# A change to a kernel

A Trainium2 kernel in Tile. Each change is traced through the code before it is run; then its result is given, and at the end why.

## The inputs

The reference program's inputs, by name, type and shape:

~~~text
x: float32 [6250, 256]
src: int32 [200000]
dst: int32 [200000]
edge_attr_3: float32 [200000, 3]
L0_gnn_W: float32 [256, 256]
L0_gnn_a_src: float32 [8, 32]
L0_gnn_a_dst: float32 [8, 32]
L0_gnn_edge_W: float32 [256, 3]
L0_gnn_edge_b: float32 [256]
L0_gnn_bias: float32 [256]
L0_mix_Wq: float32 [256, 256]
L0_mix_bq: float32 [256]
L0_mix_Wk: float32 [256, 256]
L0_mix_bk: float32 [256]
L0_mix_Wv: float32 [256, 256]
L0_mix_bv: float32 [256]
L0_mix_Wo: float32 [256, 256]
L0_mix_bo: float32 [256]
L0_mix_W1: float32 [256, 1024]
L0_mix_b1: float32 [1024]
L0_mix_W2: float32 [1024, 256]
L0_mix_b2: float32 [256]
L0_mix_ln1_g: float32 [256]
L0_mix_ln1_b: float32 [256]
L0_mix_ln2_g: float32 [256]
L0_mix_ln2_b: float32 [256]
L0_ffn_W1: float32 [256, 1024]
L0_ffn_b1: float32 [1024]
L0_ffn_Wg: float32 [1024, 8]
L0_ffn_bg: float32 [8]
L0_ffn_Wd: float32 [8, 1024, 256]
L0_ffn_bd: float32 [8, 256]
~~~

## The kernel

This version passes the check below. Parts that the changes do not touch are left out, as marked.

~~~python
import numpy as np
import concourse.bass as bass
import concourse.tile as tile
from concourse import mybir
from concourse.bass import ds
F32 = mybir.dt.float32
FR = mybir.dt.float32r
F16 = mybir.dt.float16
BF = mybir.dt.bfloat16
I32 = mybir.dt.int32
AF = mybir.ActivationFunctionType
ALU = mybir.AluOpType
# ... lines 13 to 15 left out
D = 256
# ... lines 17 to 26 left out
SENT = N
BIG = 1.0e30
WG = tuple(int(np.ceil(11.1 * (g + 1) / NG)) + 2 for g in range(NG))
WMAX = max(WG)
WIN = 113
AOFF = WIN - 1
ADUM = 6400
AROWS = ADUM + 256
COMB = ((74, 98), (50, 74), (23, 50), (10, 23), (0, 10))
NB = len(COMB)
PAIRS = tuple(((0,) if p == 24 else (47 - 2 * p, 48 - 2 * p)) for p in range(25))
MB = ((0, 10), (10, 18), (18, 23), (23, 24), (24, 25))
MBG = tuple(g0 for g0, _ in COMB)
MROW = tuple(128 * PAIRS[p1 - 1][0] for _, p1 in MB)
ROUND = ((0, 12), (12, 25))
RT = tuple(sum(len(PAIRS[p]) for p in range(*r)) for r in ROUND)
REG = tuple(128 * (t + 1) for t in RT)
# ... lines 44 to 49 stand in the diff
def host_consts():
    p = np.arange(128)
    c = {}
    c["ident"] = np.eye(128, dtype=np.float32)
    c["hh"] = (p[:, None] % 8 == p[None, :] % 8).astype(np.float32)
    k = rows_of(np.arange(16))[:, None]
    c["blk16"] = (k == np.arange(16)[None, :]).astype(np.float32)
    m = np.arange(32)[None, None, None, :]
    c["sel"] = (m == 8 * np.arange(4)[None, None, :, None] + 4 * np.arange(2)[None, :, None, None] + (p // 32)[:, None, None, None]).astype(np.float32).reshape(128, 256)
    c["iota"] = np.broadcast_to(p.astype(np.float32), (128, 128)).copy()
    c["p64"] = (p % 64).astype(np.float32)[:, None]
    cp = np.arange(16)
    c["side"] = np.concatenate([cp[None, :] < k, cp[None, :] > k], 1).astype(np.float32)
    q = p % 32
    c["mhi"] = (((p < 36) & (p % 9 < 6)) | (p == 36)).astype(np.float32)[:, None]
    c["mlo"] = (((p < 36) & (p % 9 >= 6)) | (p == 37)).astype(np.float32)[:, None]
    c["byq"] = ((np.arange(4)[None, :] == (p // 9)[:, None]) | ((p == 36) | (p == 37))[:, None]).astype(np.float32)
    c["hm"] = (np.arange(8)[None, None, :] == (4 * np.arange(2)[None, :, None] + (p // 32)[:, None, None])).astype(np.float32).reshape(128, 16)
    c["hm4"] = (np.arange(4)[None, :] == (p // 32)[:, None]).astype(np.float32)
    c["tri"] = (p[:, None] < p[None, :]).astype(np.float32)
    c["low"] = (p[None, :] < p[:, None]).astype(np.float32)
# ... lines 71 to 76 stand in the diff
    off, cols = {}, []
    n = 0
    for k, v in c.items():
        off[k] = (n, n + v.shape[1])
        n += v.shape[1]
        cols.append(v)
    return off, np.ascontiguousarray(np.concatenate(cols, 1).astype(np.float32))
COFF, CONSTS = host_consts()
def host_layout(i):
    g = lambda k: np.ascontiguousarray(np.asarray(i[k]))
    a = {}
    x = g("x")
    a["x"] = np.concatenate([x, np.zeros((NP - N, D), x.dtype)], 0)
    src, dst = g("src"), g("dst")
    it = dst.dtype
    srcp = np.concatenate([src, np.zeros(NCP * 128 - E, it)])
    dstp = np.concatenate([dst, np.full(NCP * 128 + 128 - E, SENT, it)])
# ... lines 94 to 116 left out
    pm = np.zeros((128, NSUB), np.float32)
    wl = np.full((NCP,), WMAX - 1, np.float32)
    for j in range(NSUB):
        w = WG[j // 2]
        cf[: 8 * w, j] = np.repeat(first[8 * j:8 * j + 8], w)
        pm[:, j] = np.arange(128) % w + AOFF
# ... lines 123 to 129 left out
    for b, (g0, g1) in enumerate(COMB):
# ... lines 131 to 143 left out
    a["W"] = g("L0_gnn_W")
# ... lines 145 to 167 left out
    a["tokid"] = np.arange(NP, dtype=np.float32).reshape(NT, 128).T.copy()
# ... lines 169 to 172 left out
class Plan:
    LAT = dict(T=200, S=200, V=180, P=180, D=0)
# ... lines 175 to 180 left out
        self.slots = {n: 0 for names in kinds.values() for n in names}
# ... lines 182 to 184 left out
    def spawn(self, job, rank, at=0):
        self.n += 1
        self.jobs.append(dict(job=job, rank=(rank, self.n), base=at, top=at, want=None, dead=False))
    def step(self, j):
        while True:
# ... lines 190 to 212 left out
            elif k == "put":
                i = next(i for i, h in enumerate(j["held"]) if h[0] == r[1])
                self.slots[j["held"].pop(i)[1]] = j["last"]
                self.moved = True
            elif k == "give":
                i = next(i for i, h in enumerate(j["held"]) if h[0] == r[1])
                self.new.append(j["held"].pop(i))
            elif k == "take":
                i = next(i for i, h in enumerate(self.new) if h[0] == r[1])
# ... lines 222 to 233 left out
            elif k == "spawn":
                self.spawn(r[1], r[2], j["top"])
# ... lines 236 to 278 left out
class K:
    def __init__(self, ctx, nc, tc, A, out):
        self.ctx, self.nc, self.tc, self.A, self.out = ctx, nc, tc, A, out
        ec = ctx.enter_context
        self.cst = ec(tc.tile_pool(name="cst", bufs=1))
        self.ps = ec(tc.tile_pool(name="ps", bufs=1, space=bass.MemoryType.PSUM))
        self.dr = ec(tc.tile_pool(name="dr", bufs=1, space=bass.MemoryType.DRAM))
        self.plan = Plan(dict(zh=["zh0", "zh1"], aT=["aT0", "aT1"], nu=["nu"], sm=["s0", "s1", "s2"], d=["s1", "s2"], tl=["tl0", "tl1", "tl2"]))
    def c(self, name):
        lo, hi = COFF[name]
        return self.cs[:, lo:hi]
    def bank(self, name):
        return self.ps.tile([128, 512], F32, name=self.plan.got[name], bufs=1)
    def regs(self, src, engine, most, why):
        return self.nc.values_load_multi_w_load_instructions(src, engines=[engine], min_val=0, max_val=most, skip_runtime_bounds_check_because=why)[1]
    def split(self, src, hi, lo, n):
        yield "S", 50 + 0.84 * n
        self.nc.scalar.activation(hi, src, AF.Copy)
# ... lines 297 to 315 left out
    def first(self, wk):
        nc, A, cst, dr = self.nc, self.A, self.cst, self.dr
        V, S = nc.vector, nc.scalar
# ... lines 319 to 328 left out
        self.at = dr.tile([NGP, 36, 512], F32, name="at")
        self.grec = dr.tile([128, NGP, 56], I32, name="grec")
        self.reld = dr.tile([NCP * 128], F16, name="reld")
# ... lines 332 to 334 left out
        self.iow = cst.tile([128, WMAX, 2], F16, name="iow")
# ... lines 336 to 342 left out
        self.wdd = dr.tile([NEXP, 128, 4096], F16, name="wdd")
        self.reg = [dr.tile([NEXP * REG[r] + 128, XROW], F32, name=f"reg{r}") for r in range(len(ROUND))]
        self.jk = cst.tile([128, 256], F32, name="junk")
        self.sw, self.sh, self.yi = (cst.tile([128, 1], F32, name=k) for k in ("sw", "shd", "yi"))
    def p_weights(self, wk):
        nc, A = self.nc, self.A
        V, S, PE = nc.vector, nc.scalar, nc.tensor
        W = wk.tile([128, 2, D], F32, name="Wn", bufs=1)
# ... lines 351 to 353 left out
        nc.sync.dma_start(W, A["W"].rearrange("(j p) i -> p j i", p=128))
# ... lines 355 to 359 left out
        Wf = W.rearrange("p a b -> p (a b)")
# ... lines 361 to 390 left out
        for m in range(2):
# ... lines 392 to 394 left out
            for j in range(2):
                PE.matmul(pw[:, 0:8], W[:, j, 128 * m:128 * m + 128], ab[:, j], start=(j == 0), stop=(j == 1))
# ... lines 397 to 404 left out
    def p_stats(self, wk):
        nc, V = self.nc, self.nc.vector
        for b in range(7):
# ... lines 408 to 413 left out
            self.plan.spawn(self.p_batch(wk, b, x), b)
    def p_batch(self, wk, b, x):
# ... lines 416 to 425 left out
        sl = slice(7 * b, 7 * b + 7)
        yield from self.rstd(wk, self.rs[:, sl], st[:, :, 1], 7, "pr")
        yield "V", 80
        V.scalar_tensor_tensor(self.nmr[:, sl], st[:, :, 0], -1.0, self.rs[:, sl], op0=ALU.mult, op1=ALU.mult)
        for k in range(7):
            yield ("spawn", self.p_tile(wk, 7 * b + k, x[:, k, :]), 7 * b + k)
    def p_tile(self, wk, t, x):
        nc = self.nc
        V, S, PE = nc.vector, nc.scalar, nc.tensor
# ... lines 435 to 437 left out
        S.activation(xn, x, AF.Identity, bias=self.nmr[:, t:t + 1], scale=self.rs[:, t:t + 1])
# ... lines 439 to 441 left out
        for j in range(2):
            PE.transpose(pt[:, 128 * j:128 * j + 128], xn[:, 128 * j:128 * j + 128], self.c("ident"))
# ... lines 444 to 459 left out
        r16 = row.bitcast(F16)
# ... lines 461 to 466 left out
    def p_encoder(self, wk):
        nc, A = self.nc, self.A
        V, S = nc.vector, nc.scalar
# ... lines 470 to 477 left out
        eh = wk.tile([128, D], FR, name="eh", bufs=1)
        el = wk.tile([128, D], F32, name="el", bufs=1)
        yield "V", 340
        V.tensor_tensor(est, est, esa, op=ALU.add)
        yield from self.split(est, eh, el, 256)
        yield "V", 270
        V.tensor_scalar(el, el, self.c("mlo"), None, op0=ALU.mult)
        yield "V", 340
        V.scalar_tensor_tensor(est, eh.bitcast(F32), self.c("mhi"), el, op0=ALU.mult, op1=ALU.add)
        for q in range(4):
            yield "V", 270, "i"
            V.tensor_scalar(self.est[:, q], est, self.c("byq")[:, q:q + 1], None, op0=ALU.mult)
    def p_index(self, wk):
        nc, A = self.nc, self.A
        V, S, P = nc.vector, nc.scalar, nc.gpsimd
# ... lines 493 to 502 left out
        nc.scalar.dma_start(sbr, A["slS"].to_broadcast([128, NSUB]))
# ... lines 504 to 506 left out
        self.id16 = self.cst.tile([128, 128], F16, name="id16")
        yield "V", 100
        V.tensor_copy(self.id16, self.c("ident"))
# ... lines 510 to 513 left out
        V.tensor_copy(self.iow, self.c("iota")[:, 0:WMAX, None].to_broadcast([128, WMAX, 2]))
        V.tensor_tensor(self.rel2, sbr, cfs, op=ALU.subtract)
        V.tensor_tensor(self.rel2, self.rel2, pms, op=ALU.subtract)
        on2 = self.ones[0:96, 0:1].to_broadcast([96, 256])
# ... lines 518 to 528 left out
        for n, (a, b, lim) in enumerate(tests):
# ... lines 530 to 532 left out
        for n, (a, b, lim) in list(enumerate(tests))[1:]:
# ... lines 534 to 544 left out
    def p_block(self, wk, t):
        nc, A = self.nc, self.A
        V, S, P = nc.vector, nc.scalar, nc.gpsimd
# ... lines 548 to 560 left out
        dc = lambda n: self.dc[:, ROWC * n + t:ROWC * n + t + 1].to_broadcast([128, 128])
        g16 = lambda v: v.rearrange("p (g c) -> p g c", c=16)
        rq = wk.tile([128, 128], F16, name="m_rq", bufs=1)
# ... lines 564 to 566 left out
        rc = gr[:, :, 16:32].bitcast(F16).rearrange("p g (c z) -> p g c z", z=2)
# ... lines 568 to 570 left out
        S.activation(rc[:, :, :, 1], rc[:, :, :, 0], AF.Copy)
        eq = wk.tile([128, 2, 8, 16], F32, name="m_at", bufs=1)
        for n, o in ((0, 384), (1, 256)):
            yield "V", 200, "i"
            V.tensor_tensor(eq[:, n], g16(bk[:, o:o + 128]), bk[:, 512 + 8 * n:520 + 8 * n][:, :, None].to_broadcast([128, 8, 16]), op=ALU.is_equal)
        yield "V", 340
        V.tensor_tensor(eq, eq, self.c("side").rearrange("p (n c) -> p n c", n=2)[:, :, None, :].to_broadcast([128, 2, 8, 16]), op=ALU.mult)
# ... lines 578 to 602 left out
        for k, v in enumerate((ah, al, ah)):
            nc.scalar.dma_start(aq[3 * k:3 * k + 3], v.bitcast(F32))
        yield ("set", ("pb", t), 2500)
    def p_blocks(self, wk, ts):
        for t in ts:
            if t + 2 < ROWC:
                yield ("ev", ("pb", t + 2))
            yield ("spawn", self.p_block(wk, t), 1 + 0.1 * (ROWC - t))
# ... lines 611 to 623 left out
    def prologue(self, mx):
        self.dc = mx.tile([128, 6 * ROWC], I32, name="dc", bufs=1)
        self.bad = self.cst.tile([128, 20], F32, name="bad")
        with self.tc.tile_pool(name="su", bufs=2, side="right") as wk:
            self.first(wk)
            self.nc.scalar.dma_start(self.dc, self.A["dcols"])
            pl = self.plan
            pl.spawn(self.p_weights(wk), -1)
            pl.spawn(self.p_stats(wk), -2)
            pl.spawn(self.p_encoder(wk), 101)
            pl.spawn(self.p_index(wk), 102)
            pl.spawn(self.p_blocks(mx, (12, 11)), 100)
            pl.run()
    def edge_pools(self, wk, mx):
        self.wk = wk
# ... lines 639 to 641 left out
        z = mx.tile([128, 264], F32, name="m_x1", bufs=1)
        self.nc.vector.memset(z, 0.0)
        self.nc.scalar.dma_start(self.acc.rearrange("(p a) f -> p a f", p=128), z[:, None, :].to_broadcast([128, AROWS // 128, 264]))
        for t in self.at4:
            self.nc.vector.tensor_scalar(t, self.ones[:, 0:1].to_broadcast([128, 512]), self.c("one2"), None, op0=ALU.mult)
    def e_loads(self):
        nc, wk = self.nc, self.wk
        t3 = self.tab.bitcast(F16).rearrange("n (s f) -> s n f", s=2)[:, :, 0:256]
        for i in range(NG):
# ... lines 651 to 657 left out
            rb = wk.tile([128, 2048], F16, name="rb", bufs=2)
            mk = wk.tile([128, 386], BF, name="mk", bufs=3)
            hw = wk.tile([128, 4, 256], F16, name="hw", bufs=2)
            gi = self.gi[i]
            yield "D", 1800
            nc.sync.dma_start(rb, self.reld[g * 2048:g * 2048 + 2048][None, :].to_broadcast([128, 2048]))
            nc.sync.dma_start(at4[0:36].bitcast(F32), self.at[g])
            nc.sync.dma_start(mk, self.mrow[16 * g:16 * g + 16][:, None, :].to_broadcast([16, 8, 386]))
# ... lines 666 to 684 left out
        nc, wk = self.nc, self.wk
# ... lines 686 to 691 left out
                G = wk.tile([128, 8, TROW], F32, name="G", bufs=6)
# ... lines 693 to 698 left out
    def e_scores(self):
        for i in range(NG):
# ... lines 701 to 706 left out
            for q in range(4):
                for j in range(2):
# ... lines 709 to 712 left out
                    yield ("spawn", self.e_pair(i, q, j, n), i)
            yield ("spawn", self.e_softmax(i, list(range(n - 7, n + 1))), i + 0.9)
            self.plan.spawn(self.e_done(i, n), 0)
# ... lines 716 to 718 left out
    def e_pair(self, i, q, j, n):
        nc, wk = self.nc, self.wk
        V, S, PE = nc.vector, nc.scalar, nc.tensor
        at4, rb, mk, hw, _, _ = self.ld[i]
        if j == 0:
            oht = wk.tile([128, 512], F16, name="oht", bufs=2)
# ... lines 725 to 731 left out
        at = self.st[i]
# ... lines 733 to 738 left out
        S.activation(hs, hd, AF.Copy)
# ... lines 740 to 753 left out
    def e_softmax(self, i, prs):
        nc, wk = self.nc, self.wk
        g = NG - 1 - i
        V, S, PE = nc.vector, nc.scalar, nc.tensor
        mk, gi = self.ld[i][2], self.ld[i][4]
        rc = gi[:, 16:32].bitcast(F16).rearrange("p (c z) -> p c z", z=2)
        vm = gi[:, 32:48].bitcast(BF)
        W = WG[g]
        if i >= 2:
            yield ("ev", [("ag", i - 2, 0), ("ag", i - 2, 1)])
        msk = wk.tile([128, 16, W, 2], F16, name="msk", bufs=2)
        yield "V", 60 + 17.5 * W
        V.tensor_tensor(msk, self.iow[:, None, 0:W].to_broadcast([128, 16, W, 2]), rc[:, :, None, :].to_broadcast([128, 16, W, 2]), op=ALU.is_equal)
        yield ("ev", [("g", i, 0), ("g", i, 1)])
        sp = wk.tile([128, 2, 4, 4, 8], F16, name="sp", bufs=1)
        for s in range(2):
            gv = self.gt[i, s].bitcast(F16).rearrange("p (q c) (z f) -> p z q c f", c=4, z=2)[:, :, :, :, 256:264]
# ... lines 771 to 775 left out
        at = self.st.pop(i)
# ... lines 777 to 781 left out
        S.activation(a1, at[:, 0:128], AF.Copy)
# ... lines 783 to 793 left out
        V.tensor_tensor(tm, th[:, :, None].to_broadcast([128, 2, 16]), self.c("blk16")[:, None, :].to_broadcast([128, 2, 16]), op=ALU.mult)
# ... lines 795 to 802 left out
        yield ("put", "sm")
        f = wk.tile([128, 128], F32, name="f")
        yield "V", 263
        V.tensor_tensor_scan(f, mk[:, 0:128], aT, cc[:, 0:1], op0=ALU.add, op1=ALU.max)
        m = wk.tile([128, 128], F32, name="m")
        yield "V", 263
        V.tensor_tensor_scan(m[:, 127::-1], mk[:, 128:0:-1], f[:, 127::-1], cc[:, 1:2], op0=ALU.add, op1=ALU.max)
        d = wk.tile([128, 128], F32, name="f")
        yield "V", 202
        V.tensor_tensor(d, aT, m, op=ALU.subtract)
        yield "S", 100, "i"
        S.activation(self.mref[:, g, :], m[:, 0:128:127], AF.Copy)
        ex = wk.tile([128, 128], F32, name="ex")
        yield "S", 293, "", "e"
        S.activation(ex, d, AF.Exp, scale=self.invs)
        yield ("get", "sm")
# ... lines 819 to 827 stand in the diff
        if i >= 1:
            yield ("ev", [("ag", i - 1, 0), ("ag", i - 1, 1)])
        sh = wk.tile([128, 16, W, 8], F16, name="sh", bufs=1)
        sl = wk.tile([128, 16, W, 8], F16, name="sl", bufs=1)
        w5 = [128, 8, W, 4, 2]
        for s in (1, 0):
# ... lines 834 to 843 stand in the diff
        n = 8
        j = 2 * g + s
        G = self.gt[i, s].bitcast(F16)
        W = WG[g]
        KW = W * n
# ... lines 849 to 867 stand in the diff
            nu = self.ps.tile([128, 8, W, 4], F32, name="nu", bufs=1)
            yield "T", 605 + 25 * (W > 12), "i"
            for c in range(n):
                k = 8 * s + c
                for z, (o, w) in enumerate(((0, sh), (0, sl), (264, sh))):
                    PE.matmul(nu[:, c], G[:, c, o + 128 * h:o + 128 * h + 128], w[:, k, :, 4 * h:4 * h + 4], start=(z == 0), stop=(z == 2))
            yield "S", 200 + 26.8 * W
            for q in range(4):
                S.activation(ext[32 * q:32 * q + 32, h, :KW], nu[32 * q:32 * q + 32, :n, :, q].rearrange("p c w -> p (c w)"), AF.Copy)
            yield ("put", "nu")
        yield ("set", ("ag", i, s))
        yield ("get", "sm")
        pT = self.bank("sm")
# ... lines 881 to 887 stand in the diff
        yield ("put", "sm")
        yield ("get", "sm")
        pw = self.bank("sm")
        yield "T", 443
        PE.matmul(pw[0:WIN, 0:264], oh[:KW, 0:WIN], rw[:KW], start=True, stop=True)
        ws = wk.tile([128, 264], F32, name="ws")
        yield "S", 275
        S.activation(ws[0:WIN], pw[0:WIN, 0:264], AF.Copy)
        yield ("put", "sm")
        if s == 0 or i > 0:
            yield ("ev", ("st", i - 1 + (s == 0), 1 - s))
        yield "D", 1000
        nc.sync.dma_start(self.acc[ds(self.ld[i][5][s], WIN - 1), :], ws[0:WIN - 1])
        nc.sync.dma_start(self.fp[j:j + 1, :], ws[WIN - 1:WIN])
        yield ("set", ("st", i, s), 1500)
    def edges(self):
        pl = self.plan
        pl.spawn(self.e_index(), 0)
        pl.spawn(self.e_loads(), 0)
        pl.spawn(self.e_gather(), 0)
        pl.spawn(self.e_scores(), 0)
    def c_batch(self, wk, b):
        nc, A = self.nc, self.A
        V, S, PE, P = nc.vector, nc.scalar, nc.tensor, nc.gpsimd
        g0, g1 = COMB[b]
        ng = g1 - g0
        nb = 2 * ng
        yield ("ev", [("st", NG - 1 - g, s) for g in range(g0, g1) for s in range(2)])
        if b > 0:
            yield ("ev", ("cb", b - 1))
        ei = wk.tile([64, 4], I32, name="c_ei", bufs=1)
        er = wk.tile([64, 64], I32, name="c_er", bufs=1)
        TR = wk.tile([64, 264], F32, name="c_T", bufs=1)
# ... lines 921 to 924 left out
        nc.sync.dma_start(er[:nb], A["entR"][:, 64 * b:64 * b + 64].to_broadcast([nb, 64]))
# ... lines 926 to 944 left out
        for k, (col, dum) in enumerate(((1, float(ADUM + 255)), (0, float(ADUM)))):
# ... lines 946 to 964 left out
        V.tensor_tensor(dg[:nb, :, :nb], self.c("ident")[:nb, None, 0:nb].to_broadcast([nb, 8, nb]), c8[:nb, :, None].to_broadcast([nb, 8, nb]), op=ALU.mult)
# ... lines 966 to 972 left out
        V.tensor_tensor(dg[:nb, :, :nb], bcv, ea[:nb, None, :nb].to_broadcast([nb, 8, nb]), op=ALU.add)
# ... lines 974 to 977 left out
        V.tensor_tensor(rt[:nb], rt[:nb], M[:nb, None, :].to_broadcast([nb, 2, 8]), op=ALU.subtract)
# ... lines 979 to 984 left out
        for k, R in enumerate((TR, FR_)):
            yield "V", 450
            V.tensor_tensor(R[:nb, 0:256].rearrange("p (h e) -> p h e", h=8), R[:nb, 0:256].rearrange("p (h e) -> p h e", h=8), rt[:nb, k, :, None].to_broadcast([nb, 8, 32]), op=ALU.mult)
# ... lines 988 to 996 left out
        S.activation(ro[:nb], po[:nb, 0:264], AF.Copy)
# ... lines 998 to 1001 left out
    def m_weight(self, wk, src, hi, lo, n):
# ... lines 1003 to 1009 left out
        self.nc.scalar.activation(hi, st, AF.Copy)
        yield "V", 70 + 1.05 * n
        self.nc.vector.tensor_tensor(lo, st, hi.bitcast(F32), op=ALU.subtract)
    def m_prep(self, wk):
        nc, A, V, S, PE, P = self.nc, self.A, self.nc.vector, self.nc.scalar, self.nc.tensor, self.nc.gpsimd
# ... lines 1015 to 1017 left out
        for k, n in enumerate(("Wk", "Wv")):
# ... lines 1019 to 1021 left out
        self.brow = wk.tile([96, 512], FR, name="m_brow", bufs=1)
        yield "D", 600
        nc.sync.dma_start(br, A["brow"])
        yield ("set", "br", 2500)
        yield ("ev", "br")
        yield "V", 300
        V.tensor_tensor(br[64:96, 0:256], br[64:96, 0:256], br[64:96, 256:512], op=ALU.add)
        yield "S", 500
        S.activation(self.brow, br, AF.Copy)
        yield "V", 1700
        V.tensor_tensor(br, br, self.brow.bitcast(F32), op=ALU.subtract)
        V.tensor_scalar(br, br, self.c("r1")[0:96], None, op0=ALU.mult)
        V.scalar_tensor_tensor(self.brow, self.brow.bitcast(F32), self.c("r0")[0:96], br, op0=ALU.mult, op1=ALU.add)
        self.kvacc = wk.tile([128, 2, 129], F32, name="m_x1", bufs=1)
        vt = wk.tile([128, 2, 2, 129], F32, name="m_y2", bufs=1)
        self.vt = [vt[:, k] for k in range(2)]
        yield "V", 300
# ... lines 1039 to 1049 stand in the diff
        for m in range(2):
            yield "V", 300
            V.tensor_tensor(self.kvm[:, m, 0:128].rearrange("p (h e) -> p h e", h=4), self.kvacc[:, m, 0:128].rearrange("p (h e) -> p h e", h=4), h4[:, :, None].to_broadcast([128, 4, 32]), op=ALU.mult)
            V.tensor_scalar(self.kvm[:, m, 128:132], h4, self.kvacc[:, m, 128:129], None, op0=ALU.mult)
        wqo = wk.tile([128, 2, 2, 2, 256], FR, name="m_wqo", bufs=1)
        wq, wo = wqo[:, 0], wqo[:, 1]
        self.wq = [wq[:, s] for s in range(2)]
        self.wo = [wo[:, s] for s in range(2)]
        f = lambda w: w.rearrange("p a b -> p (a b)")
        yield from self.m_weight(wk, A["Wq"], f(wq[:, 0]), f(wq[:, 1]), 512)
        yield from self.m_weight(wk, A["Wo"], f(wo[:, 0]), f(wo[:, 1]), 512)
        self.w2 = wk.tile([128, 8, 256], F32, name="m_w2", bufs=1)
        self.b1 = wk.tile([128, 8], F32, name="m_b1", bufs=1)
        self.lnr = wk.tile([128, 4, 256], F32, name="m_lnr", bufs=1)
        lnc = wk.tile([128, 4], F32, name="m_lnc", bufs=1)
        stg = wk.tile([128, 2048], F32, name="big", bufs=1)
        yield "D", 3000
# ... lines 1067 to 1070 left out
        nc.sync.dma_start(self.lnr.rearrange("p a b -> p (a b)"), A["lnrow"].to_broadcast([128, 1024]))
        yield ("set", "ml", 4000)
        yield ("ev", "ml")
        yield "V", 340
        V.tensor_tensor(self.lnr[:, 2, :], self.lnr[:, 2, :], self.lnr[:, 3, :], op=ALU.add)
        self.w1 = [self.wb[:, s].rearrange("p (j f) -> p j f", j=2) for s in range(2)]
        for j in range(2):
            sj = stg[:, 1024 * j:1024 * j + 1024]
            yield "S", 1100
            S.activation(self.w1[0][:, j], sj, AF.Copy, scale=lnc[:, j:j + 1])
            yield "V", 1200
            V.scalar_tensor_tensor(self.w1[1][:, j], sj, lnc[:, j:j + 1], self.w1[0][:, j].bitcast(F32), op0=ALU.mult, op1=ALU.subtract)
        yield ("get", "d")
        d = self.bank("d")
        yield "T", 3500
        for m in range(8):
            for j in range(2):
                PE.matmul(d[:, m:m + 1], stg[:, 1024 * j + 128 * m:1024 * j + 128 * m + 128], lnc[:, 2 + j:3 + j], start=(j == 0), stop=(j == 1))
        yield "V", 80
# ... lines 1090 to 1100 stand in the diff
        nc = self.nc
        V, S, PE = nc.vector, nc.scalar, nc.tensor
        xa = wk.tile([128, 2, 2, 128], FR, name="m_xb", bufs=2)
        yield "D", 600
        nc.sync.dma_start(xa.rearrange("p a b c -> p (a b c)").bitcast(F32), self.xt[t])
        yield ("set", ("ax", t), 2500)
        yield ("ev", ("ax", t))
        yield ("get", "d")
        d = self.bank("d")
        yield "T", 1510
        PE.matmul(d, self.on2[0:2, 0:128], self.brow[0:2, :], start=True, stop=False)
        n = 0
        for j in range(2):
            for s, w in ((0, 0), (0, 1), (1, 0)):
                PE.matmul(d, xa[:, j, s, :], self.wkv[w][:, j, :], start=False, stop=(n == 5))
                n += 1
        r = wk.tile([128, 256], F32, name="m_r", bufs=2)
        yield "S", 275
        S.activation(r, d[:, 0:256], AF.Relu, scale=-1.0)
        yield "S", 310, "", "e"
        S.activation(r, r, AF.Exp, scale=-1.0)
        kp = wk.tile([128, 256], F32, name="m_qp", bufs=2)
        yield "V", 335
        V.scalar_tensor_tensor(kp, d[:, 0:256], 0.0, r, op0=ALU.max, op1=ALU.add)
        vt = self.vt[t % 2]
        yield "S", 275, "i"
        S.activation(vt[:, :, 0:128], d[:, 256:512].rearrange("p (m f) -> p m f", m=2), AF.Copy)
        yield ("put", "d")
        yield ("get", "d")
        d = self.bank("d")
        K = min(128, N - 128 * t)
        yield "T", 460
        for m in range(2):
            PE.matmul(d[:, 129 * m:129 * m + 129], kp[:K, 128 * m:128 * m + 128], vt[:K, m, :], start=True, stop=True)
        ka = self.kvacc.rearrange("p a b -> p (a b)")
        yield "V", 340
        V.tensor_tensor(ka, ka, d[:, 0:258], op=ALU.add)
        yield ("put", "d")
        yield ("set", ("a", t))
    def norm(self, wk, y, sm, nt, bits=False):
        V, S = self.nc.vector, self.nc.scalar
        jk = self.jk
        q = wk.tile([128, 6, 2], F32, name="n_q", bufs=4)
        a = lambda k: q[:, k, 0:nt]
        yield "V", 80
        V.tensor_scalar(a(0), sm[:, 0:nt], -1.0 / D, None, op0=ALU.mult)
        for t in range(nt):
            yield "S", 493
            S.activation(jk, y[:, t], AF.Square, bias=q[:, 0, t:t + 1], accum_out=q[:, 1, t:t + 1])
        yield "V", 80
        V.tensor_scalar(a(1), a(1), 1.0 / D, 1e-5, op0=ALU.mult, op1=ALU.add)
        if bits:
            i = lambda k: a(k).bitcast(I32)
            yield "V", 70
            V.tensor_single_scalar(i(2), i(1), 1, op=ALU.arith_shift_right)
# ... lines 1156 to 1162 stand in the diff
            yield "V", 70
            V.tensor_tensor(a(3), a(2), a(2), op=ALU.mult)
            yield "V", 70
            V.scalar_tensor_tensor(a(3), a(3), -0.5, a(1), op0=ALU.mult, op1=ALU.mult)
            yield "V", 70
            V.scalar_tensor_tensor(a(o), a(3), 1.5, a(2), op0=ALU.add, op1=ALU.mult)
        yield "V", 80
        V.tensor_tensor(a(5), a(4), a(0), op=ALU.mult)
        return q
    def m_loads(self, wk):
        for p in range(25):
            nt, t0 = len(PAIRS[p]), PAIRS[p][0]
            if p >= 2:
                yield ("ev", ("b1", p - 2))
            xb = wk.tile([128, 2, 512], FR, name="m_xb", bufs=2)
            yield "D", 600, "i"
            self.nc.sync.dma_start(xb[:, 0:nt].bitcast(F32), self.xt[t0:t0 + nt].rearrange("t p f -> p t f"))
            if p >= 2:
                yield ("ev", ("b", p - 2))
            x = wk.tile([128, 2, 256], F32, name="m_x", bufs=2)
            yield "D", 600, "i"
            self.nc.sync.dma_start(x[:, 0:nt], self.A["x"][128 * t0:128 * (t0 + nt)].rearrange("(t p) f -> p t f", p=128))
            self.bx[p] = xb, x
            yield ("set", ("bx", p), 2500)
    def m_b(self, wk, p):
        nc = self.nc
        V, S, PE, P = nc.vector, nc.scalar, nc.tensor, nc.gpsimd
# ... lines 1190 to 1216 left out
        for t in range(nt):
# ... lines 1218 to 1230 left out
            V.tensor_tensor(at.rearrange("p (m h e) -> p m h e", m=2, h=4), dv[:, :, 0:128].rearrange("p m (h e) -> p m h e", h=4), z[:, :, :, None].to_broadcast([128, 2, 4, 32]), op=ALU.mult)
# ... lines 1232 to 1235 left out
            for j in range(2):
                PE.transpose(d[:, 128 * j:128 * j + 128], at[:, 128 * j:128 * j + 128], self.c("ident"))
# ... lines 1238 to 1262 left out
        for j in range(2):
            for t in range(nt):
                PE.transpose(d[:, n * j + 128 * t:n * j + 128 * t + 128], y[:, t, 128 * j:128 * j + 128], self.c("ident"))
# ... lines 1266 to 1270 left out
        g2 = lambda k: self.lnr[:, k, None, :].to_broadcast([128, nt, 256])
# ... lines 1272 to 1326 left out
        nc, V, S = self.nc, self.nc.vector, self.nc.scalar
# ... lines 1328 to 1331 left out
        V.tensor_scalar(t, sq, 1e-30, None, op0=ALU.max)
        yield "S", 300, "", "e"
        S.activation(t, t, AF.Ln)
        S.activation(t, t, AF.Exp, scale=0.5)
        yield "V", 300
        V.tensor_single_scalar(b, t.bitcast(I32), 0x7F800000, op=ALU.bitwise_and)
        V.tensor_scalar(inv, b.bitcast(F32), 2.0 ** -13, None, op0=ALU.mult)
        V.reciprocal(s, inv)
        return inv
    def x_weights(self, wk):
        nc, A = self.nc, self.A
        V, S, PE = nc.vector, nc.scalar, nc.tensor
        sq = wk.tile([128, 26], F32, name="x_sq", bufs=1)
        b = wk.tile([128, 16], F32, name="x_b", bufs=1)
        yield "D", 600
        nc.sync.dma_start(b[:, 0:8], A["fb1"])
# ... lines 1348 to 1354 stand in the diff
            for j in range(2):
                yield "S", 1050, "i"
                S.activation(jk[:, 0:1024], stg[:, 1024 * j:1024 * j + 1024], AF.Square, accum_out=sq[:, 2 * e + j:2 * e + j + 1], scale=1.0 if e < 8 else 32.0)
        yield "V", 100
        V.scalar_tensor_tensor(b[:, 8:16], b[:, 0:8], 2.0, b[:, 0:8], op0=ALU.mult, op1=ALU.mult, accum_out=sq[:, 18:19])
        yield ("get", "d")
        d = self.bank("d")
        yield "T", 430
        PE.matmul(d[:, 0:19], self.ones, sq[:, 0:19], start=True, stop=True)
        t = wk.tile([128, 2], F32, name="x_t", bufs=1)
        yield "V", 300
        V.tensor_reduce(t[:, 0:1], d[:, 0:16], axis=AX.X, op=ALU.add)
        V.tensor_reduce(t[:, 1:2], d[:, 16:19], axis=AX.X, op=ALU.add)
        yield ("put", "d")
        wi = yield from self.pow2(wk, self.sw, t[:, 0:1], "x_pw")
        hi = yield from self.pow2(wk, self.sh, t[:, 1:2], "x_ph")
        yield "V", 80
        V.tensor_tensor(self.yi, wi, hi, op=ALU.mult)
# ... lines 1373 to 1379 stand in the diff
            for j in range(2):
                sl = slice(1024 * j, 1024 * j + 1024)
                yield "S", 1050, "i"
# ... lines 1383 to 1389 stand in the diff
        V.memset(zr[:, 0:XROW], 0.0)
        V.memset(zr[:, 1280:1281], 1.0e9)
# ... lines 1392 to 1398 stand in the diff
        nc, A = self.nc, self.A
# ... lines 1400 to 1405 stand in the diff
        fw = wk.tile([128, 2, 2048], FR, name="x_fw")
        stg = wk.tile([128, 2048], F32, name="x_H", bufs=2)
        self.fb1 = wk.tile([128, 8], F32, name="x_b1")
        self.fwg = wk.tile([128, 8, 32], F32, name="x_wg")
        self.fbg = wk.tile([128, 8], F32, name="x_bg")
        self.tok = wk.tile([128, NT], F32, name="x_tok")
        yield "D", 3000
        nc.sync.dma_start(stg, A["fW1"])
        nc.sync.dma_start(self.fb1, A["fb1"])
        nc.sync.dma_start(self.fwg.rearrange("p a b -> p (a b)"), A["fWg"])
        nc.sync.dma_start(self.fbg, A["fbg"].to_broadcast([128, 8]))
        nc.sync.dma_start(self.tok, A["tokid"])
        yield ("set", "xl", 3000)
        yield ("ev", "xl")
        for j in range(2):
            sj = slice(1024 * j, 1024 * j + 1024)
            yield "S", 1050, "i"
            S.activation(fw[:, 0, sj], stg[:, sj], AF.Copy)
# ... lines 1424 to 1426 left out
        self.triB = wk.tile([128, 128], BF, name="x_tri")
        self.onB = wk.tile([128, 128], BF, name="x_on")
        self.run = wk.tile([128, len(ROUND), 8], F32, name="x_run")
        yield "V", 360
        V.tensor_copy(self.triB, self.c("tri"))
        V.tensor_copy(self.onB, self.ones)
        V.memset(self.run, 0.0)
        yield ("set", "xp")
        for b, (p0, p1) in enumerate(MB):
            yield ("ev", ("cb", b))
            for p in range(p0, p1):
                yield ("ev", ("b", p))
                if p >= 3:
                    yield ("ev", ("xh", p - 3))
                yield ("spawn", self.x_first(wk, p), 2000 + p)
        yield ("ev", "xdone")
# ... lines 1443 to 1449 stand in the diff
        self.wd = wk.tile([128, 8, 2, 8, 256], F16, name="s_wd")
        for e in range(8):
            yield "D", 600
            nc.sync.dma_start(self.wd[:, e].rearrange("p s m c -> p (s m c)"), self.wdd[e])
        yield ("set", "xw", 4000)
        yield ("ev", ["xp", "xw"])
        for r in range(len(ROUND)):
            yield from self.x_slots(wk, r)
        yield ("ev", [("xs", n) for n in range(sum(NSLOT))])
        yield ("set", "xdone")
        pool.__exit__(None, None, None)
    def x_first(self, wk, p):
        nc = self.nc
        V, S, PE, P = nc.vector, nc.scalar, nc.tensor, nc.gpsimd
        nt, t0 = len(PAIRS[p]), PAIRS[p][0]
        n = 128 * nt
# ... lines 1466 to 1484 left out
        V.tensor_tensor(x2[:, 0:nt].rearrange("p t (h e) -> p t h e", h=8), x2[:, 0:nt].rearrange("p t (h e) -> p t h e", h=8), r[:, 0:nt, :, None].to_broadcast([128, nt, 8, 32]), op=ALU.mult)
# ... lines 1486 to 1499 left out
        for j in range(2):
            for t in range(nt):
                PE.transpose(d[:, n * j + 128 * t:n * j + 128 * t + 128], xn[:, t, 128 * j:128 * j + 128], self.c("ident"))
# ... lines 1503 to 1507 left out
        Hh = wk.tile([128, 2, 8, 128], F16, name="x_Hh", bufs=2)
        Hl = wk.tile([128, 2, 8, 128], F16, name="x_Hl", bufs=2)
# ... lines 1510 to 1521 left out
        for m in range(8):
# ... lines 1523 to 1531 left out
            if m % 4 == 3:
                u = m // 4
                hv = Hf[:, 4 * u:4 * u + 4, 0:n].rearrange("p m (t c) -> p t m c", t=nt)
                for t in range(nt):
                    yield "S", 613, "i"
                    S.activation(Hh[:, t, 4 * u:4 * u + 4], hv[:, t], AF.Copy, scale=self.sh)
                    yield "V", 663
                    V.scalar_tensor_tensor(Hl[:, t, 4 * u:4 * u + 4], hv[:, t], self.sh, Hh[:, t, 4 * u:4 * u + 4], op0=ALU.mult, op1=ALU.subtract)
# ... lines 1540 to 1549 left out
        for t in range(nt):
            yield "S", 310, "i"
            S.activation(XR[t][:, 1024:1280], x2[:, t], AF.Copy)
            for s, H in ((0, Hh), (1, Hl)):
                yield "D", 600, "i"
                nc.sync.dma_start(XR[t][:, 512 * s:512 * s + 512].bitcast(F16).rearrange("p (m c) -> p m c", m=8), H[:, t].rearrange("p m c -> p (m c)"), transpose=True)
# ... lines 1556 to 1558 left out
        S.activation(ls[:, 0:n], lg[:, 0:n], AF.Copy)
# ... lines 1560 to 1567 left out
        b8 = lambda a: a[:, :, None].to_broadcast([128, nt, 8])
        sl = slice(0, nt)
        yield "V", 90
        V.tensor_tensor(q[:, 0, sl], d[:, 0:8 * nt].rearrange("p (t e) -> p t e", e=8), self.fbg[:, None, :].to_broadcast([128, nt, 8]), op=ALU.add)
        yield ("put", "d")
        yield "V", 90
        V.tensor_reduce(w[:, 0, sl], q[:, 0, sl], axis=AX.X, op=ALU.max)
        yield "V", 90
        V.tensor_tensor(q[:, 1, sl], q[:, 0, sl], b8(w[:, 0, sl]), op=ALU.subtract)
        yield "S", 130, "", "g"
        S.activation(q[:, 2, sl], q[:, 1, sl], AF.Tanh, scale=0.5)
        yield "V", 90
        V.tensor_scalar(q[:, 4, sl], q[:, 2, sl], -1.0, 1.0, op0=ALU.mult, op1=ALU.add)
        yield "V", 90
        V.reciprocal(q[:, 4, sl], q[:, 4, sl])
        yield "V", 90
        V.scalar_tensor_tensor(q[:, 2, sl], q[:, 2, sl], 1.0, q[:, 4, sl], op0=ALU.add, op1=ALU.mult)
        yield "V", 90, "i"
        V.tensor_scalar(q[:, 3, sl], q[:, 1, sl], 0.0, -8.0, op0=ALU.is_equal, op1=ALU.mult)
        yield "V", 90
        V.tensor_tensor(q[:, 3, sl], q[:, 3, sl], self.c("e8")[:, None, :].to_broadcast([128, nt, 8]), op=ALU.add)
        yield "V", 90
        V.tensor_reduce(w[:, 1, sl], q[:, 3, sl], axis=AX.X, op=ALU.min)
        yield "V", 90
        V.tensor_reduce(w[:, 2, sl], q[:, 2, sl], axis=AX.X, op=ALU.add)
        yield "V", 90
        V.tensor_scalar(w[:, 1, sl], w[:, 1, sl], 8.0, None, op0=ALU.add)
        yield "V", 90
        V.reciprocal(w[:, 5, sl], w[:, 2, sl])
        oh = wk.tile([128, 2, 8], BF, name="x_oh", bufs=4)
        yield "V", 90
        V.tensor_tensor(q[:, 4, sl], self.c("e8")[:, None, :].to_broadcast([128, nt, 8]), b8(w[:, 1, sl]), op=ALU.is_equal)
# ... lines 1600 to 1606 left out
        V.tensor_copy(oh[:, sl], q[:, 4, sl])
# ... lines 1608 to 1612 left out
        of = oh[:, sl].rearrange("p t e -> p (t e)")
# ... lines 1614 to 1624 left out
        V.tensor_tensor(q[:, 5, sl], q[:, 5, sl], q[:, 4, sl], op=ALU.mult)
        yield "V", 90
        V.tensor_reduce(w[:, 4, sl], q[:, 5, sl], axis=AX.X, op=ALU.add)
        yield "V", 90
        V.scalar_tensor_tensor(w[:, 4, sl], w[:, 1, sl], float(REG[rd]), w[:, 4, sl], op0=ALU.mult, op1=ALU.add)
# ... lines 1630 to 1636 left out
        V.tensor_copy(ix[:, sl], w[:, 4, sl])
        yield "V", 90
        V.tensor_copy(w[:, 3, sl], self.tok[:, t0:t0 + nt])
# ... lines 1640 to 1649 left out
    def x_slots(self, wk, r):
        nc, A = self.nc, self.A
        V, S, PE = nc.vector, nc.scalar, nc.tensor
# ... lines 1653 to 1684 left out
        PE.transpose(d[0:1, 0:128], h[:, 3:4], self.c("ident"))
        PE.transpose(d[0:1, 128:256], h[:, 0:1], self.c("ident"))
# ... lines 1687 to 1689 left out
        for k in range(NSLOT[r]):
# ... lines 1691 to 1695 left out
            yield ("spawn", self.x_slot(wk, r, k, n, st), 3000 + n)
    def x_slot(self, wk, r, k, n, st):
        nc, A = self.nc, self.A
        V, S, PE, P = nc.vector, nc.scalar, nc.tensor, nc.gpsimd
        reg, R = self.reg[r], REG[r]
        HT = wk.tile([128, 2, 8, 128], F16, name="s_HT", bufs=3)
# ... lines 1702 to 1709 left out
        nc.sync.dma_start(HT.rearrange("p a b c -> p (a b) c"), reg.bitcast(F16)[ds(v, 128)][:, 0:2048], transpose=True)
        nc.sync.dma_start(xr, reg[ds(v, 128)][:, 1024:1282])
        nc.sync.dma_start(bd, A["fbd"][ds(e, 1)].to_broadcast([128, 256]))
        yield ("set", ("sl", n), 4000)
        yield ("ev", ("sl", n))
# ... lines 1715 to 1721 left out
        for m in range(8):
            for s, w in ((0, 0), (0, 1), (1, 0)):
                PE.matmul(d[:, 0:256], HT[:, s, m, :], self.wd[:, ds(e, 1), w, m, :], start=(q == 0), stop=(q == 23))
# ... lines 1725 to 1741 left out
    def general(self, wk):
        nc, A, tc = self.nc, self.A, self.tc
        V, S, PE, P, sy = nc.vector, nc.scalar, nc.tensor, nc.gpsimd, nc.sync
# ... lines 1745 to 1748 left out
        sy.dma_start(st.rearrange("(p a) f -> p a f", p=128), z[:, None, :].to_broadcast([128, AROWS // 128, 272]))
        wB = wk.tile([128, 5, 256], F32, name="g_w", bufs=1)
        sy.dma_start(wB[:, 4, :], A["dstack"][36:37, :].to_broadcast([128, 256]))
        for k, r in enumerate((0, 1, 2, 36)):
            sy.dma_start(wB[:, k, :], A["estack"][r:r + 1, :].to_broadcast([128, 256]))
        tf = self.tab.bitcast(F16)
        with tc.For_i(0, NCP, 1) as i:
# ... lines 1756 to 1761 left out
            sy.dma_start(db, A["dstE"][ds(i, 1), :].to_broadcast([128, 128]))
# ... lines 1763 to 1771 left out
            for o, g in ((hs, gs), (hd, gd)):
                v = g.bitcast(F16)
# ... lines 1774 to 1792 left out
            V.tensor_tensor(dg, self.c("ident")[:, None, :].to_broadcast([128, 8, 128]), al[:, :, None].to_broadcast([128, 8, 128]), op=ALU.mult)
            M = wk.tile([128, 8], F32, name="g_M", bufs=1)
            tm = wk.tile([128, 4, 128], F32, name="g_tm", bufs=1)
            for u in range(2):
# ... lines 1797 to 1799 left out
                V.tensor_tensor(tm, bv, eb[:, None, :].to_broadcast([128, 4, 128]), op=ALU.add)
# ... lines 1801 to 1814 left out
            b = lambda t, k: t[:, k, :, None].to_broadcast([128, 8, 32])
# ... lines 1816 to 1825 left out
    def fallback(self):
        nc, tc = self.nc, self.tc
        rv = nc.values_load(self.flag[0:1, 0:1], min_val=0, max_val=1 << 24, skip_runtime_bounds_check_because="a count of misplaced edges")
        with tc.If(rv > 0):
            with tc.tile_pool(name="gk", bufs=1) as wk:
                self.general(wk)
            self.plan0, pl = self.plan, Plan(self.plan.kinds)
            self.plan = pl
            for k in ["mixed", "wd"] + [("cb", b) for b in range(NB)] + [("b", p) for p in range(25)] + [("st", NG - 1, s) for s in range(2)]:
                pl.events[k] = 0
            pl.spawn(self.x_prep(lambda: None), 2000)
            pl.spawn(self.x_rounds(lambda: None), 2900)
            pl.run()
def body(nc, tc, A, out):
    from contextlib import ExitStack
    with ExitStack() as ctx:
        o = K(ctx, nc, tc, A, out)
        ctx.enter_context(tc.manual_schedule())
        with tc.tile_pool(name="cm", bufs=1) as cm:
            mix = tc.tile_pool(name="mx", bufs=1)
            mx = mix.__enter__()
            o.prologue(mx)
            edge = tc.tile_pool(name="wk", bufs=2, side="right")
            o.edge_pools(edge.__enter__(), mx)
# ... lines 1850 to 1856 stand in the diff
        o.fallback()
        return o
def kernel(**inputs):
    import concourse.bacc as bacc
    from concourse.bass_utils import run_bass_kernel_spmd
    nc = bacc.Bacc("TRN2", target_bir_lowering=False, num_devices=1)
    arrays = {"in_" + k: v for k, v in host_layout(inputs).items()}
    A = {k[3:]: nc.dram_tensor(k, v.shape, mybir.dt.from_np(v.dtype), kind="ExternalInput").ap() for k, v in arrays.items()}
    out = nc.dram_tensor("out", (N, D), F32, kind="ExternalOutput").ap()
    with tile.TileContext(nc) as tc:
        body(nc, tc, A, out)
    r = run_bass_kernel_spmd(nc, [arrays], core_ids=[0])
    return r.results[0]["out"]
~~~

## The check

Each version is built for the chip and then run in the instruction-level simulator with its race detector on. The run must end, and the outputs must be finite and agree with the reference within bounds. A version can fail by a data race, a semaphore race, a deadlock, NaN or inf, wrong values, a read of memory that it has not written, or a refusal by the build. The simulator fills memory that was never written with NaN and refuses most reads of bytes that still belong to an earlier tile. Tile gives a tile its slot at its first write; tiles of one tag take their slots in the order in which the code first writes them, while other ready work may be reordered; a deadlock over slots is found when the kernel is built.

## Change 1, to the kernel above

~~~diff
--- before.py
+++ after.py
@@ -44,6 +44,8 @@
 NSLOT = tuple(t + 7 for t in RT)
 XROW = 1282
 HID = 1024
+ORDER = dict(a=(8, 0.3), b=(24, 2.9), w=(16, 0))
+place = lambda k, n=0: ORDER[k][0] + ORDER[k][1] * n
 NEXP = 8
 def rows_of(v):
     return np.ascontiguousarray(np.repeat(v.reshape((4, 4) + v.shape[1:]).swapaxes(0, 1).reshape(v.shape), 8, axis=0))
@@ -71,6 +73,7 @@
     c["sel8"] = ((p % 32)[:, None] == np.arange(8)[None, :]).astype(np.float32)
     c["e8"] = np.broadcast_to(np.arange(8, dtype=np.float32), (128, 8)).copy()
     c["one2"] = ((p == 36) | (p == 37)).astype(np.float32)[:, None]
+    c["two8"] = (p[:, None] % 8 == np.arange(8)[None, :]).astype(np.float32)
     c["pcol"] = p.astype(np.float32)[:, None]
     c["r0"] = (p % 32 == 0).astype(np.float32)[:, None]
     c["r1"] = (p % 32 == 1).astype(np.float32)[:, None]
@@ -819,9 +822,9 @@
         xp = self.bank("sm")
         yield "T", 110
         PE.transpose(xp[:, 0:128], ex, self.c("ident"))
-        eh = wk.tile([128, 128], F16, name="eh")
-        el = wk.tile([128, 128], F16, name="el")
-        byq = lambda t: t.rearrange("p (q c h) -> p q c h", q=4, c=4)
+        e2 = wk.tile([128, 16, 2, 8], F16, name="eh")
+        eh, el = e2[:, :, 0, :], e2[:, :, 1, :]
+        byq = lambda t: t.rearrange("p (q c) h -> p q c h", q=4)
         xq = xp[:, 0:128].rearrange("p (c q h) -> p q c h", q=4, c=4)
         yield from self.split(xq, byq(eh), byq(el), 128)
         yield ("put", "sm")
@@ -834,10 +837,10 @@
             for o, e in ((sh, eh), (sl, el)):
                 yield "V", 60 + 34.5 * W, "i"
                 V.tensor_tensor(o[:, 8 * s:8 * s + 8].rearrange("p c w (h z) -> p c w h z", z=2), msk[:, 8 * s:8 * s + 8][:, :, :, None, :].to_broadcast(w5),
-                                e[:, 64 * s:64 * s + 64].rearrange("p (c h z) -> p c h z", c=8, z=2)[:, :, None].to_broadcast(w5), op=ALU.mult)
-            yield ("spawn", self.e_aggregate(i, s, msk, eh, el, sh, sl), i + 1.5)
+                                e[:, 8 * s:8 * s + 8].rearrange("p c (h z) -> p c h z", z=2)[:, :, None].to_broadcast(w5), op=ALU.mult)
+            yield ("spawn", self.e_aggregate(i, s, msk, e2, sh, sl), i + 1.5)
         yield ("set", ("sx", i))
-    def e_aggregate(self, i, s, msk, eh, el, sh, sl):
+    def e_aggregate(self, i, s, msk, e2, sh, sl):
         nc, wk = self.nc, self.wk
         V, S, PE = nc.vector, nc.scalar, nc.tensor
         g = NG - 1 - i
@@ -849,19 +852,18 @@
         ext = wk.tile([128, 2, 128], F32, name="ext")
         oh = wk.tile([128, 128], F32, name="oh")
         sq = wk.tile([128, 128], F32, name="sq", bufs=1)
-        yield "S", 562, "i"
+        yield "S", 705, "i"
         S.activation(sq[:KW, :WIN], self.c("iota")[:KW, :WIN], AF.Square, bias=self.rel2[:KW, j:j + 1])
         S.activation(oh[:KW, :WIN], sq[:KW, :WIN], AF.Relu, bias=self.ones[:KW, 0:1], scale=-1.0)
         yield ("get", "sm")
         dn = self.bank("sm")
-        yield "T", 405, "i"
+        yield "T", 205, "i"
         for c in range(n):
             k = 8 * s + c
-            for z, e in enumerate((eh, el)):
-                PE.matmul(dn[0:8, W * c:W * c + W], e[:, 8 * k:8 * k + 8], msk[:, k, :, 0], start=(z == 0), stop=(z == 1))
-        dS = wk.tile([8, 128], F32, name="dS")
+            PE.matmul(dn[0:16, W * c:W * c + W], e2[:, k].rearrange("p z h -> p (z h)"), msk[:, k, :, 0], start=True, stop=True)
+        dS = wk.tile([16, 128], F32, name="dS")
         yield "S", 50 + 6.7 * W
-        S.activation(dS[:, :KW], dn[0:8, :KW], AF.Copy)
+        S.activation(dS[:, :KW], dn[0:16, :KW], AF.Copy)
         yield ("put", "sm")
         for h in range(2):
             yield ("get", "nu")
@@ -881,7 +883,7 @@
         yield "T", 225
         for h in range(2):
             PE.transpose(pT[:KW, 128 * h:128 * h + 128], ext[:, h, :KW], self.c("ident"))
-        PE.transpose(pT[:KW, 256:264], dS[:, :KW], self.c("ident")[0:8, 0:8])
+        PE.matmul(pT[:KW, 256:264], dS[:, :KW], self.c("two8")[0:16], start=True, stop=True)
         rw = wk.tile([128, 264], F32, name="rw")
         yield "S", 275
         S.activation(rw[:KW], pT[:KW, 0:264], AF.Copy)
@@ -1039,11 +1041,11 @@
         V.memset(self.kvacc, 0.0)
         for k in range(2):
             V.memset(self.vt[k], 1.0)
-        yield ("spawn", self.x_weights(wk), 1070)
+        yield ("spawn", self.x_weights(wk), place("w"))
         for t in range(NT):
             if t >= 2:
                 yield ("ev", ("a", t - 2))
-            yield ("spawn", self.m_a(wk, t), 1000 + t)
+            yield ("spawn", self.m_a(wk, t), place("a", t))
         yield ("ev", [("a", NT - 1), ("a", NT - 2), "wd"])
         self.kvm = wk.tile([128, 2, 132], F32, name="m_kvm", bufs=1)
         h4 = self.c("hm4")
@@ -1090,11 +1092,11 @@
         V.tensor_tensor(self.b1, self.b1, d[:, 0:8], op=ALU.add)
         yield ("put", "d")
         self.bx = {}
-        yield ("spawn", self.m_loads(wk), 1099)
+        yield ("spawn", self.m_loads(wk), place("b"))
         for p in range(25):
             if p >= 1:
                 yield ("ev", ("b1", p - 1))
-            yield ("spawn", self.m_b(wk, p), 1100 + p)
+            yield ("spawn", self.m_b(wk, p), place("b", p))
         yield ("ev", [("b", p) for p in range(25)])
         yield ("set", "mixed")
     def m_a(self, wk, t):
@@ -1156,7 +1158,7 @@
             yield "V", 70
             V.tensor_scalar(i(2), i(2), -1.0, float(0x5F3759DF), op0=ALU.mult, op1=ALU.add)
         else:
-            yield "S", 190, "", "e"
+            yield "S", 333, "", "e"
             S.activation(a(2), a(1), AF.Ln)
             S.activation(a(2), a(2), AF.Exp, scale=-0.5)
         for o in (2, 2, 4) if bits else (4,):
@@ -1348,7 +1350,7 @@
         for e in range(9):
             stg = wk.tile([128, 2048], F32, name="m_w2", bufs=1)
             jk = wk.tile([128, 2048], F32, name="m_wqo", bufs=1)
-            yield "D", 600, "i"
+            yield "D", 3500, "i"
             nc.sync.dma_start(stg, A["fWd"][128 * e:128 * e + 128] if e < 8 else A["fW1"])
             yield ("set", ("xw", e), 4000)
             yield ("ev", ("xw", e))
@@ -1373,7 +1375,7 @@
         for e in range(8):
             stg = wk.tile([128, 2048], F32, name="m_w2", bufs=1)
             h = wk.tile([128, 2, 2048], F16, name="m_wqo", bufs=1)
-            yield "D", 600, "i"
+            yield "D", 3500, "i"
             nc.sync.dma_start(stg, A["fWd"][128 * e:128 * e + 128])
             yield ("set", ("xv", e), 4000)
             yield ("ev", ("xv", e))
@@ -1383,7 +1385,7 @@
                 S.activation(h[:, 0, sl], stg[:, sl], AF.Copy, scale=self.sw)
                 yield "V", 1200
                 V.scalar_tensor_tensor(h[:, 1, sl], stg[:, sl], self.sw, h[:, 0, sl], op0=ALU.mult, op1=ALU.subtract)
-            yield "D", 600
+            yield "D", 3500
             nc.sync.dma_start(self.wdd[e], h.rearrange("p s f -> p (s f)"))
         zr = wk.tile([128, 2048], F32, name="m_w2", bufs=1)
         yield "V", 1400
@@ -1392,7 +1394,7 @@
         yield "D", 600
         for r in range(len(ROUND)):
             for e in range(NEXP + 1):
-                yield "D", 2500, "i"
+                yield "D", 3000, "i"
                 nc.sync.dma_start(self.reg[r][e * REG[r]:e * REG[r] + 128], zr[:, 0:XROW])
         yield ("set", "wd", 3000)
     def x_prep(self, close):
@@ -1400,6 +1402,7 @@
         V, S, PE = nc.vector, nc.scalar, nc.tensor
         yield ("ev", [("st", NG - 1, 0), ("st", NG - 1, 1)])
         close()
+        yield ("set", "xo")
         self.plan.kinds["d"] = ["s1", "s2", "s0", "zh0", "zh1", "aT0", "aT1", "nu"]
         pool = self.tc.tile_pool(name="xm", bufs=1, side="right")
         wk = pool.__enter__()
@@ -1443,7 +1446,7 @@
         pool.__exit__(None, None, None)
     def x_rounds(self, close):
         nc = self.nc
-        yield ("ev", ["mixed", "wd"])
+        yield ("ev", ["mixed", "wd", "xo"])
         close()
         pool = self.tc.tile_pool(name="xs", bufs=1)
         wk = pool.__enter__()
@@ -1850,7 +1853,7 @@
             o.edges()
             o.plan.spawn(o.p_blocks(mx, tuple(range(10, -1, -1))), 0)
             o.plan.spawn(o.comb_chain(cm), 500)
-            o.plan.spawn(o.m_prep(mx), 1000)
+            o.plan.spawn(o.m_prep(mx), place("a"))
             o.plan.spawn(o.x_prep(lambda: edge.__exit__(None, None, None)), 2000)
             o.plan.spawn(o.x_rounds(lambda: mix.__exit__(None, None, None)), 2900)
             o.plan.run()
~~~

### Trace

Step 1. The diff, hunk by hunk.
- `ORDER` and `place(k, n)`: pure host numbers, ranks 8+0.3n, 24+2.9n and 16.
- `c["two8"]`: a new [128, 8] constant, 32 bytes per partition, placed before `pcol`.
- `e_softmax`: two tiles `eh`, `el` of [128,128] F16 become one tile `e2` [128,16,2,8] F16 under tag `eh`. The views `eh`, `el` and the rearrange `byq` change.
- The weight multiply slices `e[:, 8*s:8*s+8]`. `e_aggregate` now receives `e2`.
- `e_aggregate`: `dn` goes from 8 to 16 rows and from two matmuls to one per chunk. `dS` becomes [16,128]. The `dS` transpose becomes a matmul with `two8`.
- `m_prep`: ranks of `x_weights`, `m_a`, `m_loads` and `m_b` change; `body` changes the rank of `m_prep`.
- `norm`, `x_weights` and others: planned costs only.
- `x_prep` sets `"xo"`; `x_rounds` also waits for it.

Step 2. The constant. `p[:, None] % 8 == np.arange(8)[None, :]` gives [128, 8]. `COFF` is built by the loop over `c.items()`, so every offset after it shifts with the concatenated array. `self.c(name)` reads through `COFF`. The load of `self.cs` is left out. No printed read of constants uses a literal column, and 32 bytes is small growth.

Step 3. The layout of `e2`. Element (k, z, h) sits at 16k+8z+h. `eh` is [128,16,8] with steps 16, 1; `el` starts 8 later. `byq` turns k into (q c) with q=4, c=4, so k = 4q+c. The old form "p (q c h)" gave the same k and h. The source `xq` is unchanged and has shape [128,4,4,8], which matches. For `split`, the printed write is `activation(hi, src, AF.Copy)`; the second half is left out and received the same logical shapes before. Both halves cover all 256 elements between them, so no part of `e2` is unwritten provided `split` still fills `lo`.

Step 4. The multiply. `e[:, 8*s:8*s+8]` is [128,8,8]. Its rearrange with z=2 gives [128,8,4,2], and `[:, :, None]` then broadcasts to `w5 = [128,8,W,4,2]`. For s=0 this takes k=0..7, for s=1 k=8..15. Formerly, columns 64s+8c+h meant k=8s+c, the same values. Only the chunk step changes, from 8 to 16; h and z stay contiguous, so the number of dimensions is not raised.

Step 5. Does the single tile break slot reuse? Tag `eh` has two slots by the pool's `bufs=2`, 512 bytes each, against 2×256 for each of two tags before. Softmax i=0 and i=1 take the two slots, and i=2 needs slot 0. Its `yield ("ev", [("ag", i - 2, 0), ("ag", i - 2, 1)])` comes before that first write, and `("ag", i, s)` is set after the `dn` matmuls and the `nu` loops. Every reader of the i=0 tile is thus emitted earlier. The last trip, i=NG-1, behaves as the middle one does.

Step 6. The `dn` matmuls. `e2[:, k].rearrange("p z h -> p (z h)")` is 16 contiguous F16 columns, so the stationary is [128,16] and the moving operand `msk[:, k, :, 0]` is [128,W], also F16. Output is `dn[0:16, W*c:W*c+W]`. The first trip writes columns 0..W-1, a middle one (c=4) 4W..5W-1, the last 7W..8W-1; together these fill `KW = 8W`. `WMAX` is ceil(11.1)+2 = 14, so KW is at most 112, inside a bank and inside `dS`'s 128 columns.

Step 7. Does `start=True` on each chunk destroy its neighbours? The Trainium skill's PSUM page says that this flag clears bits over the bank but not data, and that only a later non-start matmul would be affected. No chunk has a second matmul now, so nothing accumulates across a cleared bit. The copy `dn[0:16, :KW]` reads only rows and columns just written.

Step 8. The sum of high and low parts. `PE.matmul(pT[:KW, 256:264], dS[:, :KW], self.c("two8")[0:16], ...)` has K=16, M=KW, N=8. Rows 0..7 hold the high sums for heads 0..7, rows 8..15 the low sums; `two8[r, h]` is 1 where r%8==h, so column h is high plus low. Both operands are FP32, in SBUF, starting at partition 0. The old code added these in PSUM within `dn`; the new one adds the same FP32 quantities here. Multiplication by 1 and 0 stays finite since both are written.

Step 9. The matmul follows two transposes into the same bank at columns 0..255. It clears bits there without touching data, and 256..263 is overwritten. All three are TensorE writes in issue order on the same rows of the array family; K differs (KW columns of `ext` against 16 rows of `dS`). Could different row tiles collide? `ext` spans 128 partitions, while `dS` sits at row group 0; the full-array transposes include that group. The PSUM page's hazard concerns two row tiles of one tiling mode, and the former transpose of the 8-row `dS` used row group 0 likewise. Matmuls also start and complete in program order. The copy to `rw` takes Tile's dependency on all three.

Step 10. The ranks. Do smaller ranks remove any order? The waits stay: `("a", t - 2)`, then `[("a", NT-1), ("a", NT-2), "wd"]` before `m_wqo` and `m_w2` are reused by `m_prep`. `x_weights` writes those tags until `("set", "wd", 3000)`, so they cannot interleave. `m_xb` has two slots: `m_a` uses them under the t-2 wait, and `m_loads` starts only after all `m_a`, with `("b1", p - 2)`.

Step 11. Tags shared with `p_block` (such as `m_at`) in the same pool: does earlier `m_prep` overtake them? `p_blocks` ranks are about 1 to 2.3, still below 8. Any event gating lies in lines 1015 to 1017, which are left out. The banks of kind `d` are `s1`, `s2`, shared with `sm`. The printed jobs put a bank before getting the next; `m_b`'s gets are left out.

Step 12. `"xo"`. With mixing early, `"mixed"` and `"wd"` can precede the end of the edges, and `x_rounds` would close `mx`, whose tiles serve `p_block`, and open `xs` while `edge` is open. The new wait closes this: `x_prep` sets `"xo"` after `close()`. In `fallback`, a new `Plan` lacks `"xo"` in its preset list, which looks like a stall. However, `pl.spawn(self.x_prep(lambda: None), 2000)` runs there, its `st` events are preset, and it reaches `yield ("set", "xo")`. `x_prep` then waits for `"xdone"` only later, so there is no cycle.

Step 13. The changed costs (705, 205, 333, 3500, 3000) only feed the planner; data order is Tile's dependencies, which do not read them.

Step 14. Weighing. No fault follows from printed lines. The riskiest new access is the read of `dS[:, :KW]` with `two8[0:16]`; it is closed by `S.activation(dS[:, :KW], dn[0:16, :KW], AF.Copy)` and the constant's own definition. The residual risk is a new plan order meeting an unseen wait in `m_prep` or `m_b`. The forecast is a pass.

Verdict before the run: it passes the check (chance of passing: 80 in 100).

### Result

The version deadlocked.

~~~text
DeadlockException: Deadlock detected!
Tile ws_12946 (needed by I-12965, InstActivation from kernel.py::897) is waiting for a slot of tag 'ws' (without tag= or offset=, a tile's tag is its name) of pool 'wk' (bufs=2); all of that tag's slots are held by ws_12550, ws_12587.
Tile zh1_13000 (needed by I-13014, InstMatmult from kernel.py::747) is waiting for a slot of tag 'zh1' (without tag= or offset=, a tile's tag is its name) of pool 'ps' (bufs=1); all of that tag's slots are held by zh1_12885.
Tile G_13334 (needed by I-13352, InstDMACopy from kernel.py::698) is waiting for a slot of tag 'G' (without tag= or offset=, a tile's tag is its name) of pool 'wk' (bufs=6); all of that tag's slots are held by G_11993, G_12206, G_12437, G_12636, G_12880, G_13083.
Tile rb_13277 (needed by I-13300, InstDMACopy from kernel.py::666) is waiting for a slot of tag 'rb' (without tag= or offset=, a tile's tag is its name) of pool 'wk' (bufs=2); all of that tag's slots are held by rb_12498, rb_12821.
If the tiles on a line above must be live at the same time, raise bufs= for their tag or give some of them another tag.
  line 1869, in kernel: with tile.TileContext(nc) as tc:
~~~

## Trying a fix

The ScalarE write I-12965 wants a third `ws`, while `ws_12550` and `ws_12587` still await their stores. `e_aggregate` writes `ws` before `yield ("ev", ("st", ...))` and the planned "D" slot, and nothing counts live `ws` tiles: `ag` is set before `pT`. Stores run (i,1), (i,0), (i+1,1). `place("w")` gives `x_weights` rank 16, below i + 1.5 for late groups, and its eighteen "D" 3000 turns likely hold those stores back, while loads of rank 0 pass. The sync queue then likely has the `rb_13277` load before the old store; `rb`, `zh1` and `G` wait behind blocked engines. A repair can bound aggregates to two unfinished stores. Waiting just before `ws` would move the overrun to `oh` and `rw`; the wait belongs before every two-slot write.

~~~diff
--- before.py
+++ after.py
@@ -853,4 +853,6 @@
         oh = wk.tile([128, 128], F32, name="oh")
         sq = wk.tile([128, 128], F32, name="sq", bufs=1)
+        if i > 0:
+            yield ("ev", ("st", i - 1, s))
         yield "S", 705, "i"
         S.activation(sq[:KW, :WIN], self.c("iota")[:KW, :WIN], AF.Square, bias=self.rel2[:KW, j:j + 1])
~~~

Aggregate (i,s) now writes `oh`, `ext`, `dS`, `rw` or `ws` only after the store of (i-1,s) is emitted, so at most two of each are live. That store depends only on earlier aggregates, and the waiting job holds no bank, so the wait adds no cycle. The risk is the shifted plan: later `ag` events hold back softmax, and left-out waits for `rb`, `G` or `mk` may miss a bound, or the early ranks may expose another tag. A pass is somewhat more likely. Chance of passing: 64 in 100.

The patched version passed the check.

The run confirms that with the new wait at the start of `e_aggregate` the version passes; the patched version was not run on a chip. The patch cures the fault for the check. It gives up the overlap of aggregate (i,s) with (i-1,s), and the `st` event adds a planned 1500 after the stores. That `x_weights` held the stores back, and what sat on the sync queue, stay guesses; no run tested them alone. One sentence of the try is too broad: directly before the `ws` copy, `oh` and `rw` have already met their last reader, the `pw` matmul, so a wait there would not overrun them but would hold an `sm` bank. Only a wait ahead of that matmul would leave them live.

## Why change 1 failed

The deciding rule, that a tile takes its slot at its first write, comes from the check's description. Under `tc.manual_schedule()` the issue order stands. A third fill ahead of the store that frees the first is not yet a deadlock, since the two are on different queues. It becomes one when that store sits behind an instruction that itself waits for work behind the fill; the blocked `rb` load fits this. Before the change no event limited the fills to two either; the old plan, with ranks of 1000 and above for the mixer jobs and the old costs, gave an order that passed.

On a chip. The build stops while the instructions are being ordered, so no program exists and nothing reaches a chip.

The trace in hindsight. Step 13 stopped short: "only feed the planner; data order is Tile's dependencies, which do not read them". The step took issue order to be harmless. Costs and ranks decide which job issues next, and with two slots that order can deadlock. Steps 10 and 11 tested the new ranks only against mixer events and shared tags and banks, and no step visited `ws`.

Step 14's "No fault follows from printed lines" was wrong in that the printed code showed the missing bound: (i-1,1), (i-1,0) and (i,1) may all have filled `ws` before the first store goes out, three tiles for two slots. `place("a", t)` starts at 8, ahead of aggregation's `i + 1.5` from i=7 on, and `x_weights` at 16 is ahead from i=15 on. `dn` is also costed 205 instead of 405. Which number tipped it was not run; the patched version keeps them all.

Step 9 also misnames a dimension: for the `ext` transposes KW is the output row count; the contraction is 128.

To carry over. When a change alters planner ranks or costs under a manual schedule, count for each tag how many jobs can fill a tile before the event wait that precedes its release, and let an event or another fixed order, not the planner's timing, keep that within `bufs`. Where only the plan keeps it, the new plan has to be checked again.
